# A change to a kernel

A Trainium2 kernel in Tile for eight cores. Each change is traced through the code before it is run; then its result is given, and at the end why.

## The inputs

From the reference program:

~~~python
kernel_name = 'mk_xattn_ffn_d2_seqx_r8_1f18a5'
~~~

The reference program's inputs, by name, type and shape, before any split over the cores:

~~~text
x: bfloat16 [8, 128, 128]
ctx_768: bfloat16 [8, 128, 96]
L0_xattn_Wq: bfloat16 [128, 128]
L0_xattn_bq: bfloat16 [128]
L0_xattn_Wkv: bfloat16 [256, 96]
L0_xattn_bkv: bfloat16 [256]
L0_xattn_Wo: bfloat16 [128, 128]
L0_xattn_bo: bfloat16 [128]
L0_ffn_router_w: bfloat16 [8, 128]
L0_ffn_expert_fc: bfloat16 [8, 128, 512]
L0_ffn_expert_proj: bfloat16 [8, 128, 512]
L1_xattn_Wq: bfloat16 [128, 128]
L1_xattn_bq: bfloat16 [128]
L1_xattn_Wk: bfloat16 [96, 128]
L1_xattn_bk: bfloat16 [128]
L1_xattn_Wv: bfloat16 [96, 128]
L1_xattn_bv: bfloat16 [128]
L1_xattn_Wo: bfloat16 [128, 128]
L1_xattn_bo: bfloat16 [128]
L1_ffn_Wg: bfloat16 [128, 8]
L1_ffn_bg: bfloat16 [8]
L1_ffn_W1: bfloat16 [8, 128, 256]
L1_ffn_b1: bfloat16 [8, 256]
L1_ffn_W2: bfloat16 [8, 256, 128]
L1_ffn_b2: bfloat16 [8, 128]
~~~

## The kernel

This version passes the check below.

~~~python
import math
import concourse.tile as tile
from concourse import bass, mybir
BF = mybir.dt.bfloat16
F32 = mybir.dt.float32
U32 = mybir.dt.uint32
ALU = mybir.AluOpType
ACT = mybir.ActivationFunctionType
AX = mybir.AxisListType
ENG = mybir.EngineType
WARM = True
def input_shard_spec():
    b = ("core_a", "core_b", "hbm")
    return {"x": (b, None, None), "ctx_768": (b, None, None)}
def kernel(tc, ins, outs):
    nc = tc.nc
    out = outs[0]
    pe, dve, act, pool = nc.tensor, nc.vector, nc.scalar, nc.gpsimd
    mm = pe.matmul
    with (
        tc.sbuf_pool(name="sb", bufs=1) as sb,
        tc.sbuf_pool(name="wk", bufs=2) as wk,
        tc.psum_pool(name="pbig", bufs=3) as pbig,
        tc.psum_pool(name="psm", bufs=2) as psm,
        tc.psum_pool(name="pacc", bufs=2) as pacc,
        tc.psum_pool(name="pdum", bufs=1) as pdum,
        tc.manual_schedule(engines={ENG.PE, ENG.DVE, ENG.Activation, ENG.Pool, ENG.SP}),
    ):
        def T(shape, dt, name):
            return sb.tile(shape, dt, name=name)
        def small(shape, dt, name):
            return psm.tile(shape, dt, name=name, tag="small")
        def bank(shape, name):
            return pbig.tile(shape, F32, name=name, tag="big")
        ident = T([128, 128], BF, "ident")
        ones = T([128, 512], BF, "ones")
        eps = T([128, 1], F32, "eps")
        iota8 = T([128, 8], F32, "iota8")
        v1 = [T([128, 16, 9], BF, f"v1_{i}") for i in range(2)]
        wkp = [T([96, 4, 136], BF, f"wkp{i}") for i in range(2)]
        bkp = [T([1, 4, 136], BF, f"bkp{i}") for i in range(2)]
        e8 = T([8, 8, 128], BF, "e8")
        xs = T([128, 128], BF, "xs")
        ctx = T([128, 96], BF, "ctx")
        wkv = T([128, 2, 96], BF, "wkv")
        wq0 = T([128, 128], BF, "wq0")
        wo0 = T([128, 128], BF, "wo0")
        rw = T([8, 128], BF, "rw")
        fc = T([128, 8, 512], BF, "fc")
        proj = T([128, 8, 512], BF, "proj")
        wq1 = T([128, 128], BF, "wq1")
        wk1 = T([96, 128], BF, "wk1")
        wv1 = T([96, 128], BF, "wv1")
        wo1 = T([128, 128], BF, "wo1")
        wg = T([128, 8], BF, "wg")
        w1 = T([128, 8, 256], BF, "w1")
        w2 = T([128, 8, 2, 128], BF, "w2")
        b1 = T([8, 256], BF, "b1")
        row = T([1, 2048 + 64], BF, "row")
        ROW = {}
        off = 0
        for n, w in (("L0_xattn_bkv", 256), ("L0_xattn_bq", 128), ("L0_xattn_bo", 128), ("L1_xattn_bk", 128), ("L1_xattn_bv", 128),
                     ("L1_xattn_bq", 128), ("L1_xattn_bo", 128), ("L1_ffn_bg", 8), ("L1_ffn_b2", 1024)):
            ROW[n] = row[0:1, off:off + w]
            off += w
        def ldrow(n):
            src = ins[n][:] if len(ins[n].shape) == 1 else ins[n][:].flatten()
            nc.sync.dma_start(out=ROW[n], in_=src.unsqueeze(0))
        nc.sync.dma_start(out=xs[:], in_=ins["x"][0])
        act.dma_start(out=ctx[:], in_=ins["ctx_768"][0])
        nc.sync.dma_start(out=wkv[:], in_=ins["L0_xattn_Wkv"].rearrange("(a p) c -> p a c", p=128))
        act.dma_start(out=wq0[:], in_=ins["L0_xattn_Wq"][:, :])
        act.preload_act_table_set("natural_log_exp_and_others")
        ldrow("L0_xattn_bkv")
        ldrow("L0_xattn_bq")
        nc.sync.dma_start(out=wo0[:], in_=ins["L0_xattn_Wo"][:, :])
        ldrow("L0_xattn_bo")
        nc.sync.dma_start(out=rw[:], in_=ins["L0_ffn_router_w"][:, :])
        nc.sync.dma_start(out=wk1[:], in_=ins["L1_xattn_Wk"][:, :])
        nc.sync.dma_start(out=wv1[:], in_=ins["L1_xattn_Wv"][:, :])
        ldrow("L1_xattn_bk")
        ldrow("L1_xattn_bv")
        nc.sync.dma_start(out=wq1[:], in_=ins["L1_xattn_Wq"][:, :])
        ldrow("L1_xattn_bq")
        ldrow("L1_xattn_bo")
        nc.sync.dma_start(out=wo1[:], in_=ins["L1_xattn_Wo"][:, :])
        nc.sync.dma_start(out=wg[:], in_=ins["L1_ffn_Wg"][:, :])
        ldrow("L1_ffn_bg")
        nc.sync.dma_start(out=b1[:], in_=ins["L1_ffn_b1"][:, :])
        ldrow("L1_ffn_b2")
        dve.memset(ones[:], 1.0)
        pool.memset(ident[:], 1.0)
        pool.affine_select(out=ident[:], in_=ident[:], compare_op=ALU.is_equal, fill=0.0, base=0,
                           pattern=[[-1, 128]], channel_multiplier=1)
        dve.memset(eps[:], 1e-5)
        for i in range(2):
            dve.memset(wkp[i][:], 0.0)
            dve.memset(bkp[i][:], 0.0)
            dve.memset(v1[i][:, :, 8:9], 1.0)
        for e in range(0, 8, 2):
            pool.dma_start(out=proj[:, e:e + 2], in_=ins["L0_ffn_expert_proj"][e:e + 2].rearrange("e d h -> d e h"))
        for e in range(0, 8, 2):
            pool.dma_start(out=fc[:, e:e + 2], in_=ins["L0_ffn_expert_fc"][e:e + 2].rearrange("e d h -> d e h"))
        def lhs_pad(t, v):
            f = t.rearrange("c v k -> c (v k)")
            return f[:, 128 * v:128 * v + 128]
        dum = pdum.tile([128, 512], F32, name="dum")
        def warm(n, w=128):
            if WARM:
                for _ in range(n):
                    mm(dum[:, 0:w], lhsT=ones[:, 0:128], rhs=ones[:, 0:w], start=True, stop=True)
        def transpose_ps(src, rows, cols, name="tp"):
            ps = small([cols, rows], BF, name)
            pe.transpose(ps[:], src, ident[:rows, :rows])
            return ps
        def copy(eng, out_, in_):
            if eng is act:
                act.copy(out=out_, in_=in_)
            else:
                eng.tensor_copy(out=out_, in_=in_)
        def transpose(src, rows, cols, name, eng=dve):
            ps = transpose_ps(src, rows, cols)
            dst = T([cols, rows], BF, name)
            copy(eng, dst[:], ps[:])
            return dst
        def stats(src):
            st = wk.tile([128, 6], F32, name="st", tag="st")
            dve.bn_stats(out=st[:], in_=src)
            mv = wk.tile([128, 2], F32, name="mv", tag="mv")
            dve.bn_aggr(out=mv[:], in_=st[:])
            lg = wk.tile([128, 1], F32, name="lg", tag="lg")
            act.activation(lg[:], mv[:, 1:2], ACT.Ln, bias=eps[:])
            rs = wk.tile([128, 1], F32, name="rs", tag="rs")
            act.activation(rs[:], lg[:], ACT.Exp, scale=-0.5)
            return mv, rs
        def normalize(src, mv, rs, name):
            xn = T([128, 128], BF, "xn" + name)
            dve.tensor_scalar(out=xn[:], in0=src, scalar1=mv[:, 0:1], scalar2=rs[:], op0=ALU.subtract, op1=ALU.mult)
            return transpose(xn[:], 128, 128, "xT" + name)
        def keys(i, bk):
            kps = bank([128, 4, 128], "kps")
            for v in range(4):
                mm(kps[:, v], lhsT=lhs_pad(wkp[i][:], v), rhs=ctxT[:], start=True, stop=False)
                mm(kps[:, v], lhsT=lhs_pad(bkp[i][:], v), rhs=ones[0:1, 0:128], start=False, stop=True)
            k = T([128, 4, 128], BF, f"kexp{i}")
            act.copy(out=k[:].rearrange("r v m -> r (v m)"), in_=kps[:].rearrange("r v m -> r (v m)"))
            return k
        def values(i, w, b, eng):
            vps = small([128, 16, 8], F32, "vps")
            mm(vps[:], lhsT=ctxT[:], rhs=w, start=True, stop=False)
            mm(vps[:], lhsT=ones[0:1, 0:128], rhs=b, start=False, stop=True)
            copy(eng, v1[i][:, :, 0:8], vps[:])
        warm(8, 512)
        mv, rs = stats(xs[:])
        ctxT = transpose(ctx[:], 128, 96, "ctxT", act)
        ps = small([96, 2, 128], BF, "tp2")
        for a in range(2):
            pe.transpose(ps[:, a], wkv[:, a], ident[:])
        wkvh = ps[:].rearrange("c a (h k j) -> c (a h) k j", h=8, k=2)
        def pad_dst(t):
            return t.rearrange("c v (q k) -> c v q k", k=8)[:, :, 0:16:4, :]
        act.copy(out=pad_dst(wkp[0][:]), in_=wkvh[:, :, 0, :].rearrange("c (p v) j -> c v p j", v=4))
        wv0 = T([96, 16, 8], BF, "wv0")
        act.copy(out=wv0[:], in_=wkvh[:, :, 1, :])
        bkv = ROW["L0_xattn_bkv"].rearrange("o (h k j) -> o h k j", h=16, k=2)
        pool.tensor_copy(out=pad_dst(bkp[0][:]), in_=bkv[:, :, 0, :].rearrange("o (p v) j -> o v p j", v=4))
        ps = transpose_ps(wq0[:], 128, 128)
        wq0T = T([128, 128], BF, "wq0T")
        xT = normalize(xs[:], mv, rs, "0")
        dve.tensor_copy(out=wq0T[:], in_=ps[:])
        kexp0 = keys(0, None)
        values(0, wv0[:].rearrange("c h j -> c (h j)"), bkv[:, :, 1, :], act)
        tasks = []
        def bg(n=1):
            for _ in range(min(n, len(tasks))):
                tasks.pop(0)()
        projT = T([128, 8, 4, 128], BF, "projT")
        def proj_task(e, eng):
            def f():
                p_ = small([128, 4, 128], BF, "tpp")
                for c in range(4):
                    pe.transpose(p_[:, c], proj[:, e, c * 128:(c + 1) * 128], ident[:])
                copy(eng, projT[:, e].rearrange("h c d -> h (c d)"), p_[:].rearrange("h c d -> h (c d)"))
            return f
        def attention(xT, wqT, bq, kexp, v, hook):
            qps = small([128, 128], F32, "qps")
            mm(qps[:], lhsT=bq, rhs=ones[0:1, 0:128], start=True, stop=False)
            mm(qps[:], lhsT=wqT, rhs=xT[:], start=False, stop=True)
            q = wk.tile([128, 128], BF, name="q", tag="q")
            dve.tensor_copy(out=q[:], in_=qps[:])
            O = pacc.tile([128, 16, 9], F32, name="O", tag="acc")
            def scores(p):
                S = bank([128, 4, 128], "S")
                r = slice(32 * p, 32 * p + 32)
                for i in range(4):
                    mm(S[:, i], lhsT=kexp[r, i, :], rhs=q[r, :], start=True, stop=True)
                return S
            S = [scores(0), scores(1)]
            PT = []
            for p in range(4):
                pt = wk.tile([128, 512], BF, name="PT", tag="PT", bufs=4)
                act.activation(pt[:], S[p][:].rearrange("k v q -> k (v q)"), ACT.Exp, scale=1.0 / math.sqrt(8.0))
                PT.append(pt)
                if p + 2 < 4:
                    S.append(scores(p + 2))
                hook(p)
                if p:
                    av(O, PT[p - 1], v, p - 1)
            av(O, PT[3], v, 3)
            rec = wk.tile([128, 16], F32, name="rec", tag="rec")
            dve.reciprocal(out=rec[:], in_=O[:, :, 8])
            On = wk.tile([128, 16, 8], BF, name="On", tag="On")
            dve.tensor_tensor(out=On[:], in0=O[:, :, 0:8], in1=rec[:].unsqueeze(2).to_broadcast([128, 16, 8]), op=ALU.mult)
            return On
        def av(O, pt, v, p):
            for i in range(4):
                mm(O[:, 4 * p + i, :], lhsT=pt[:, i * 128:(i + 1) * 128], rhs=v[:, 4 * p + i, :], start=True, stop=True)
        tasks += [proj_task(e, dve) for e in range(5)]
        wo0T = T([128, 128], BF, "wo0T")
        rwT = T([128, 8], BF, "rwT")
        def hook0(p):
            if p == 0:
                copy(dve, wo0T[:], transpose_ps(wo0[:], 128, 128)[:])
                copy(dve, rwT[:], transpose_ps(rw[:], 8, 128)[:])
            bg(1)
        On = attention(xT, wq0T[:], ROW["L0_xattn_bq"], kexp0, v1[0], hook0)
        x1 = pacc.tile([128, 128], F32, name="x1", tag="acc")
        mm(x1[:], lhsT=ident[:], rhs=xs[:], start=True, stop=False)
        mm(x1[:], lhsT=ones[0:1, 0:128], rhs=ROW["L0_xattn_bo"], start=False, stop=False)
        oT = transpose(On[:].rearrange("q h j -> q (h j)"), 128, 128, "oT0")
        mm(x1[:], lhsT=oT[:], rhs=wo0T[:], start=False, stop=True)
        bg(5)
        tasks += [proj_task(e, act) for e in range(5, 8)]
        bg(2)
        mv, rs = stats(x1[:])
        xT = normalize(x1[:], mv, rs, "1")
        acc = wk.tile([128, 128], F32, name="acc", tag="xacc", bufs=3)
        act.copy(out=acc[:], in_=x1[:])
        bg(1)
        lg0 = T([128, 8], F32, "lg0")
        m80 = T([128, 8], F32, "m80")
        i80 = T([128, 8], U32, "i80")
        oh = T([128, 8], F32, "oh")
        pool.iota(iota8[:], pattern=[[1, 8]], base=0, channel_multiplier=0, allow_small_or_imprecise_dtypes=True)
        def up0(e):
            h = bank([128, 4, 128], "h")
            for c in range(4):
                mm(h[:, c], lhsT=fc[:, e, c * 128:(c + 1) * 128], rhs=xT[:], start=True, stop=True)
            return h
        hs = {0: up0(0)}
        lps = small([128, 8], F32, "lps")
        mm(lps[:], lhsT=xT[:], rhs=rwT[:], start=True, stop=True)
        hs[1] = up0(1)
        dve.tensor_copy(out=lg0[:], in_=lps[:])
        dve.max(out=m80[:], in_=lg0[:])
        dve.max_index(out=i80[:], in_max=m80[:], in_values=lg0[:])
        i80f = T([128, 1], F32, "i80f")
        dve.tensor_copy(out=i80f[:], in_=i80[:, 0:1])
        sq = {}
        o2 = {}
        def act0(e):
            r = wk.tile([128, 512], BF, name="r", tag="r", bufs=4)
            act.activation(r[:], hs[e][:].rearrange("h c t -> h (c t)"), ACT.Relu)
            s = wk.tile([128, 512], BF, name="s", tag="s", bufs=4)
            (pool if e in (1, 3, 5) else dve).tensor_tensor(out=s[:], in0=r[:], in1=r[:], op=ALU.mult)
            sq[e] = s
        def down0(e):
            o2[e] = pacc.tile([128, 128], F32, name="o2", tag="acc")
            for c in range(4):
                mm(o2[e][:], lhsT=sq[e][:, c * 128:(c + 1) * 128], rhs=projT[:, e, c], start=c == 0, stop=c == 3)
        order = list(range(8))
        acc_ = [acc]
        def comb0(e):
            n = wk.tile([128, 128], F32, name="nacc", tag="xacc", bufs=3)
            dve.scalar_tensor_tensor(out=n[:], in0=o2[e][:], scalar=oh[:, e:e + 1], in1=acc_[0][:], op0=ALU.mult, op1=ALU.add)
            acc_[0] = n
        for e in range(8):
            act0(e)
            if e == 0:
                dve.tensor_scalar(out=oh[:], in0=iota8[:], scalar1=i80f[:], scalar2=None, op0=ALU.is_equal)
            if e + 2 < 8:
                hs[e + 2] = up0(e + 2)
            if e >= 1:
                down0(e - 1)
            if e >= 2:
                comb0(e - 2)
        down0(7)
        comb0(6)
        comb0(7)
        x2 = acc_[0]
        pool.tensor_copy(out=pad_dst(wkp[1][:]), in_=wk1[:].rearrange("c (p v j) -> c v p j", p=4, v=4))
        pool.tensor_copy(out=pad_dst(bkp[1][:]), in_=ROW["L1_xattn_bk"].rearrange("c (p v j) -> c v p j", p=4, v=4))
        pool.dma_start(out=w1[:], in_=ins["L1_ffn_W1"].rearrange("e d h -> d e h"))
        pool.dma_start(out=w2[:], in_=ins["L1_ffn_W2"].rearrange("e (h c) d -> h e c d", c=2))
        pool.tensor_copy(out=e8[:], in_=ident[0:8, 0:8].unsqueeze(2).to_broadcast([8, 8, 128]))
        values(1, wv1[:], ROW["L1_xattn_bv"], act)
        kexp1 = keys(1, None)
        mv, rs = stats(x2[:])
        xT = normalize(x2[:], mv, rs, "2")
        On = attention(xT, wq1[:], ROW["L1_xattn_bq"], kexp1, v1[1], lambda p: None)
        act.preload_act_table_set("natural_log_exp_and_others")
        y = pacc.tile([128, 128], F32, name="y", tag="acc")
        mm(y[:], lhsT=ones[0:1, 0:128], rhs=ROW["L1_xattn_bo"], start=True, stop=False)
        oT = transpose(On[:].rearrange("q h j -> q (h j)"), 128, 128, "oT1")
        mm(y[:], lhsT=oT[:], rhs=wo1[:], start=False, stop=True)
        x3 = T([128, 128], F32, "x3")
        dve.tensor_tensor(out=x3[:], in0=y[:], in1=x2[:], op=ALU.add)
        mv, rs = stats(x3[:])
        act.preload_act_table(ACT.Gelu)
        def bias1(k):
            h = bank([128, 2, 2, 128], "h1")
            for c in range(2):
                mm(h[:, c], lhsT=b1[:, c::2], rhs=e8[:, 2 * k:2 * k + 2, :], start=c == 0, stop=False, skip_group_check=True)
            return h
        hb = [bias1(0), bias1(1), bias1(2)]
        xT = normalize(x3[:], mv, rs, "3")
        def up1(k):
            for c in range(2):
                for j in range(2):
                    mm(hb[k][:, c, j], lhsT=w1[:, 2 * k + j, c::2], rhs=xT[:], start=False, stop=c == 1 and j == 1, skip_group_check=True)
        up1(0)
        lps = small([128, 8], F32, "lps")
        mm(lps[:], lhsT=xT[:], rhs=wg[:], start=True, stop=False)
        mm(lps[:], lhsT=ones[0:1, 0:128], rhs=ROW["L1_ffn_bg"], start=False, stop=True)
        up1(1)
        up1(2)
        m8 = T([128, 8], F32, "m81")
        i8 = T([128, 8], U32, "i81")
        lg1 = T([128, 8], F32, "lg1")
        nm = T([128, 1], F32, "nm")
        th = T([128, 8], F32, "th")
        dve.tensor_copy(out=lg1[:], in_=lps[:])
        dve.max(out=m8[:], in_=lg1[:])
        dve.tensor_scalar(out=nm[:], in0=m8[:, 0:1], scalar1=-0.1, scalar2=None, op0=ALU.mult)
        gl = {}
        def gelu(k):
            g_ = wk.tile([128, 2, 2, 128], BF, name="gl", tag="r", bufs=4)
            act.activation(g_[:].rearrange("h a b t -> h (a b t)"), hb[k][:].rearrange("h a b t -> h (a b t)"), ACT.Gelu)
            gl[k] = g_
        gelu(0)
        act.activation(th[:], lg1[:], ACT.Tanh, scale=0.1, bias=nm[:])
        dve.max_index(out=i8[:], in_max=m8[:], in_values=lg1[:])
        i8f = T([128, 2], F32, "i8f")
        dve.tensor_copy(out=i8f[:], in_=i8[:, 0:2])
        mk = T([128, 8], F32, "mk")
        mk2 = T([128, 8], F32, "mk2")
        dve.tensor_scalar(out=mk[:], in0=iota8[:], scalar1=i8f[:, 0:1], scalar2=None, op0=ALU.is_equal)
        dve.tensor_scalar(out=th[:], in0=th[:], scalar1=-1.0, scalar2=1.0, op0=ALU.mult, op1=ALU.add)
        dve.scalar_tensor_tensor(out=mk2[:], in0=iota8[:], scalar=i8f[:, 1:2], in1=mk[:], op0=ALU.is_equal, op1=ALU.add)
        ex = T([128, 8], F32, "ex")
        dve.reciprocal(out=ex[:], in_=th[:])
        dve.tensor_scalar(out=ex[:], in0=ex[:], scalar1=2.0, scalar2=-1.0, op0=ALU.mult, op1=ALU.add)
        ge = T([128, 8], F32, "ge")
        dve.tensor_tensor(out=ge[:], in0=ex[:], in1=mk2[:], op=ALU.mult)
        zz = T([128, 1], F32, "zz")
        sm = T([128, 1], F32, "sm")
        dn = T([128, 1], F32, "dn")
        acc_ = [None]
        dps = {}
        def down1(e):
            k, j = divmod(e, 2)
            o = pacc.tile([128, 128], F32, name="o2", tag="acc")
            mm(o[:], lhsT=ones[0:1, 0:128], rhs=ROW["L1_ffn_b2"][:, 128 * e:128 * e + 128], start=True, stop=False)
            for c in range(2):
                mm(o[:], lhsT=gl[k][:, c, j], rhs=w2[:, e, c], start=False, stop=c == 1)
            dps[e] = o
        def comb1(e):
            n = wk.tile([128, 128], F32, name="nacc", tag="xacc", bufs=3)
            if e:
                dve.scalar_tensor_tensor(out=n[:], in0=dps[e][:], scalar=ge[:, e:e + 1], in1=acc_[0][:], op0=ALU.mult, op1=ALU.add)
            else:
                dve.tensor_scalar(out=n[:], in0=dps[e][:], scalar1=ge[:, 0:1], scalar2=None, op0=ALU.mult)
            acc_[0] = n
        for k in range(4):
            if k:
                gelu(k)
            if k == 1:
                hb.append(bias1(3))
                up1(3)
            down1(2 * k)
            down1(2 * k + 1)
            comb1(2 * k)
            comb1(2 * k + 1)
            if k == 0:
                dve.tensor_reduce(out=zz[:], in_=ex[:], axis=AX.X, op=ALU.add)
                dve.tensor_reduce(out=sm[:], in_=ge[:], axis=AX.X, op=ALU.add)
                dve.scalar_tensor_tensor(out=dn[:], in0=zz[:], scalar=1e-9, in1=sm[:], op0=ALU.mult, op1=ALU.add)
                dve.reciprocal(out=dn[:], in_=dn[:])
        mine = T([128, 128], BF, "mine")
        dve.scalar_tensor_tensor(out=mine[:], in0=acc_[0][:], scalar=dn[:], in1=x3[:], op0=ALU.mult, op1=ALU.add)
        every = T([128, 8, 128], BF, "every")
        with tc.collective(replica_groups=[list(range(8))], shared_outs=[every[:]], sems=1) as cc:
            (recv,) = cc.sems
            cc.remote_dma_broadcast_einops(every[:], mine[:], remote_sem=recv, repeat="R p f -> S p R f")
            cc.wait_inc(recv, 16, acquire=[every[:]])
        nc.sync.dma_start(out=out.rearrange("b t d -> t b d"), in_=every[:])
~~~

## The check

Each version is built for the chip and then run in the instruction-level simulator with its race detector on. The run must end, and the outputs must be finite and agree with the reference within bounds. A version can fail by a data race, a semaphore race, a deadlock, NaN or inf, wrong values, a read of memory that it has not written, or a refusal by the build. The simulator fills memory that was never written with NaN and refuses most reads of bytes that still belong to an earlier tile. Tile gives a tile its slot at its first write; tiles of one tag take their slots in the order in which the code first writes them, while other ready work may be reordered; a deadlock over slots is found when the kernel is built.

## Change 1, to the kernel above

~~~diff
--- before.py
+++ after.py
@@ -69,9 +69,9 @@
         nc.sync.dma_start(out=xs[:], in_=ins["x"][0])
         act.dma_start(out=ctx[:], in_=ins["ctx_768"][0])
         nc.sync.dma_start(out=wkv[:], in_=ins["L0_xattn_Wkv"].rearrange("(a p) c -> p a c", p=128))
-        act.dma_start(out=wq0[:], in_=ins["L0_xattn_Wq"][:, :])
+        ldrow("L0_xattn_bkv")
+        nc.sync.dma_start(out=wq0[:], in_=ins["L0_xattn_Wq"][:, :])
         act.preload_act_table_set("natural_log_exp_and_others")
-        ldrow("L0_xattn_bkv")
         ldrow("L0_xattn_bq")
         nc.sync.dma_start(out=wo0[:], in_=ins["L0_xattn_Wo"][:, :])
         ldrow("L0_xattn_bo")
@@ -88,7 +88,8 @@
         ldrow("L1_ffn_bg")
         nc.sync.dma_start(out=b1[:], in_=ins["L1_ffn_b1"][:, :])
         ldrow("L1_ffn_b2")
-        dve.memset(ones[:], 1.0)
+        dve.memset(ones[:, 0:128], 1.0)
+        dve.memset(ones[:, 128:512], 1.0)
         pool.memset(ident[:], 1.0)
         pool.affine_select(out=ident[:], in_=ident[:], compare_op=ALU.is_equal, fill=0.0, base=0,
                            pattern=[[-1, 128]], channel_multiplier=1)
@@ -106,7 +107,7 @@
             return f[:, 128 * v:128 * v + 128]
         dum = pdum.tile([128, 512], F32, name="dum")
         def warm(n, w=128):
-            if WARM:
+            if WARM and n > 0:
                 for _ in range(n):
                     mm(dum[:, 0:w], lhsT=ones[:, 0:128], rhs=ones[:, 0:w], start=True, stop=True)
         def transpose_ps(src, rows, cols, name="tp"):
@@ -140,8 +141,9 @@
         def keys(i, bk):
             kps = bank([128, 4, 128], "kps")
             for v in range(4):
-                mm(kps[:, v], lhsT=lhs_pad(wkp[i][:], v), rhs=ctxT[:], start=True, stop=False)
-                mm(kps[:, v], lhsT=lhs_pad(bkp[i][:], v), rhs=ones[0:1, 0:128], start=False, stop=True)
+                mm(kps[:, v], lhsT=lhs_pad(wkp[i][:], v), rhs=ctxT[:], start=v == 0, stop=False, skip_group_check=True)
+            for v in range(4):
+                mm(kps[:, v], lhsT=lhs_pad(bkp[i][:], v), rhs=ones[0:1, 0:128], start=False, stop=v == 3, skip_group_check=True)
             k = T([128, 4, 128], BF, f"kexp{i}")
             act.copy(out=k[:].rearrange("r v m -> r (v m)"), in_=kps[:].rearrange("r v m -> r (v m)"))
             return k
@@ -150,9 +152,10 @@
             mm(vps[:], lhsT=ctxT[:], rhs=w, start=True, stop=False)
             mm(vps[:], lhsT=ones[0:1, 0:128], rhs=b, start=False, stop=True)
             copy(eng, v1[i][:, :, 0:8], vps[:])
-        warm(8, 512)
+        warm(21)
         mv, rs = stats(xs[:])
-        ctxT = transpose(ctx[:], 128, 96, "ctxT", act)
+        ctxT = transpose(ctx[:], 128, 96, "ctxT")
+        warm(1)
         ps = small([96, 2, 128], BF, "tp2")
         for a in range(2):
             pe.transpose(ps[:, a], wkv[:, a], ident[:])
@@ -163,12 +166,13 @@
         wv0 = T([96, 16, 8], BF, "wv0")
         act.copy(out=wv0[:], in_=wkvh[:, :, 1, :])
         bkv = ROW["L0_xattn_bkv"].rearrange("o (h k j) -> o h k j", h=16, k=2)
-        pool.tensor_copy(out=pad_dst(bkp[0][:]), in_=bkv[:, :, 0, :].rearrange("o (p v) j -> o v p j", v=4))
-        ps = transpose_ps(wq0[:], 128, 128)
-        wq0T = T([128, 128], BF, "wq0T")
+        warm(4)
         xT = normalize(xs[:], mv, rs, "0")
-        dve.tensor_copy(out=wq0T[:], in_=ps[:])
+        dve.tensor_copy(out=pad_dst(bkp[0][:]), in_=bkv[:, :, 0, :].rearrange("o (p v) j -> o v p j", v=4))
+        warm(1)
+        wq0T = transpose(wq0[:], 128, 128, "wq0T")
         kexp0 = keys(0, None)
+        warm(2)
         values(0, wv0[:].rearrange("c h j -> c (h j)"), bkv[:, :, 1, :], act)
         tasks = []
         def bg(n=1):
@@ -182,12 +186,13 @@
                     pe.transpose(p_[:, c], proj[:, e, c * 128:(c + 1) * 128], ident[:])
                 copy(eng, projT[:, e].rearrange("h c d -> h (c d)"), p_[:].rearrange("h c d -> h (c d)"))
             return f
-        def attention(xT, wqT, bq, kexp, v, hook):
+        def attention(xT, wqT, bq, kexp, v, hook, fill):
             qps = small([128, 128], F32, "qps")
-            mm(qps[:], lhsT=bq, rhs=ones[0:1, 0:128], start=True, stop=False)
-            mm(qps[:], lhsT=wqT, rhs=xT[:], start=False, stop=True)
+            mm(qps[:], lhsT=wqT, rhs=xT[:], start=True, stop=False)
+            mm(qps[:], lhsT=bq, rhs=ones[0:1, 0:128], start=False, stop=True)
             q = wk.tile([128, 128], BF, name="q", tag="q")
             dve.tensor_copy(out=q[:], in_=qps[:])
+            warm(3)
             O = pacc.tile([128, 16, 9], F32, name="O", tag="acc")
             def scores(p):
                 S = bank([128, 4, 128], "S")
@@ -195,15 +200,16 @@
                 for i in range(4):
                     mm(S[:, i], lhsT=kexp[r, i, :], rhs=q[r, :], start=True, stop=True)
                 return S
-            S = [scores(0), scores(1)]
+            S = [scores(0), scores(1), scores(2)]
             PT = []
             for p in range(4):
                 pt = wk.tile([128, 512], BF, name="PT", tag="PT", bufs=4)
                 act.activation(pt[:], S[p][:].rearrange("k v q -> k (v q)"), ACT.Exp, scale=1.0 / math.sqrt(8.0))
                 PT.append(pt)
-                if p + 2 < 4:
-                    S.append(scores(p + 2))
+                if p == 1:
+                    S.append(scores(3))
                 hook(p)
+                warm(fill[p])
                 if p:
                     av(O, PT[p - 1], v, p - 1)
             av(O, PT[3], v, 3)
@@ -223,38 +229,42 @@
                 copy(dve, wo0T[:], transpose_ps(wo0[:], 128, 128)[:])
                 copy(dve, rwT[:], transpose_ps(rw[:], 8, 128)[:])
             bg(1)
-        On = attention(xT, wq0T[:], ROW["L0_xattn_bq"], kexp0, v1[0], hook0)
+        On = attention(xT, wq0T[:], ROW["L0_xattn_bq"], kexp0, v1[0], hook0, (0, 0, 0, 0))
         x1 = pacc.tile([128, 128], F32, name="x1", tag="acc")
         mm(x1[:], lhsT=ident[:], rhs=xs[:], start=True, stop=False)
         mm(x1[:], lhsT=ones[0:1, 0:128], rhs=ROW["L0_xattn_bo"], start=False, stop=False)
+        pool.tensor_copy(out=pad_dst(wkp[1][:]), in_=wk1[:].rearrange("c (p v j) -> c v p j", p=4, v=4))
+        pool.tensor_copy(out=pad_dst(bkp[1][:]), in_=ROW["L1_xattn_bk"].rearrange("c (p v j) -> c v p j", p=4, v=4))
+        pool.iota(iota8[:], pattern=[[1, 8]], base=0, channel_multiplier=0, allow_small_or_imprecise_dtypes=True)
+        kexp1 = keys(1, None)
         oT = transpose(On[:].rearrange("q h j -> q (h j)"), 128, 128, "oT0")
+        values(1, wv1[:], ROW["L1_xattn_bv"], act)
         mm(x1[:], lhsT=oT[:], rhs=wo0T[:], start=False, stop=True)
-        bg(5)
-        tasks += [proj_task(e, act) for e in range(5, 8)]
+        tasks.append(proj_task(5, act))
+        bg(1)
+        mv, rs = stats(x1[:])
+        tasks += [proj_task(e, act) for e in (6, 7)]
         bg(2)
-        mv, rs = stats(x1[:])
+        warm(8)
         xT = normalize(x1[:], mv, rs, "1")
         acc = wk.tile([128, 128], F32, name="acc", tag="xacc", bufs=3)
         act.copy(out=acc[:], in_=x1[:])
-        bg(1)
-        lg0 = T([128, 8], F32, "lg0")
         m80 = T([128, 8], F32, "m80")
         i80 = T([128, 8], U32, "i80")
+        i80f = T([128, 1], F32, "i80f")
         oh = T([128, 8], F32, "oh")
-        pool.iota(iota8[:], pattern=[[1, 8]], base=0, channel_multiplier=0, allow_small_or_imprecise_dtypes=True)
         def up0(e):
             h = bank([128, 4, 128], "h")
             for c in range(4):
                 mm(h[:, c], lhsT=fc[:, e, c * 128:(c + 1) * 128], rhs=xT[:], start=True, stop=True)
             return h
-        hs = {0: up0(0)}
+        hs = {0: up0(0), 1: up0(1)}
         lps = small([128, 8], F32, "lps")
         mm(lps[:], lhsT=xT[:], rhs=rwT[:], start=True, stop=True)
-        hs[1] = up0(1)
-        dve.tensor_copy(out=lg0[:], in_=lps[:])
-        dve.max(out=m80[:], in_=lg0[:])
-        dve.max_index(out=i80[:], in_max=m80[:], in_values=lg0[:])
-        i80f = T([128, 1], F32, "i80f")
+        hs[2] = up0(2)
+        bg(1)
+        dve.max(out=m80[:], in_=lps[:])
+        dve.max_index(out=i80[:], in_max=m80[:], in_values=lps[:])
         dve.tensor_copy(out=i80f[:], in_=i80[:, 0:1])
         sq = {}
         o2 = {}
@@ -265,21 +275,21 @@
             (pool if e in (1, 3, 5) else dve).tensor_tensor(out=s[:], in0=r[:], in1=r[:], op=ALU.mult)
             sq[e] = s
         def down0(e):
-            o2[e] = pacc.tile([128, 128], F32, name="o2", tag="acc")
+            if e % 4 == 0:
+                o2[e // 4] = pacc.tile([128, 4, 128], F32, name="o2", tag="acc")
             for c in range(4):
-                mm(o2[e][:], lhsT=sq[e][:, c * 128:(c + 1) * 128], rhs=projT[:, e, c], start=c == 0, stop=c == 3)
-        order = list(range(8))
+                mm(o2[e // 4][:, e % 4], lhsT=sq[e][:, c * 128:(c + 1) * 128], rhs=projT[:, e, c], start=c == 0, stop=c == 3)
         acc_ = [acc]
         def comb0(e):
             n = wk.tile([128, 128], F32, name="nacc", tag="xacc", bufs=3)
-            dve.scalar_tensor_tensor(out=n[:], in0=o2[e][:], scalar=oh[:, e:e + 1], in1=acc_[0][:], op0=ALU.mult, op1=ALU.add)
+            dve.scalar_tensor_tensor(out=n[:], in0=o2[e // 4][:, e % 4], scalar=oh[:, e:e + 1], in1=acc_[0][:], op0=ALU.mult, op1=ALU.add)
             acc_[0] = n
         for e in range(8):
             act0(e)
             if e == 0:
                 dve.tensor_scalar(out=oh[:], in0=iota8[:], scalar1=i80f[:], scalar2=None, op0=ALU.is_equal)
-            if e + 2 < 8:
-                hs[e + 2] = up0(e + 2)
+            if e + 3 < 8:
+                hs[e + 3] = up0(e + 3)
             if e >= 1:
                 down0(e - 1)
             if e >= 2:
@@ -288,32 +298,44 @@
         comb0(6)
         comb0(7)
         x2 = acc_[0]
-        pool.tensor_copy(out=pad_dst(wkp[1][:]), in_=wk1[:].rearrange("c (p v j) -> c v p j", p=4, v=4))
-        pool.tensor_copy(out=pad_dst(bkp[1][:]), in_=ROW["L1_xattn_bk"].rearrange("c (p v j) -> c v p j", p=4, v=4))
         pool.dma_start(out=w1[:], in_=ins["L1_ffn_W1"].rearrange("e d h -> d e h"))
         pool.dma_start(out=w2[:], in_=ins["L1_ffn_W2"].rearrange("e (h c) d -> h e c d", c=2))
         pool.tensor_copy(out=e8[:], in_=ident[0:8, 0:8].unsqueeze(2).to_broadcast([8, 8, 128]))
-        values(1, wv1[:], ROW["L1_xattn_bv"], act)
-        kexp1 = keys(1, None)
         mv, rs = stats(x2[:])
+        x2h = T([128, 128], BF, "x2h")
+        x2l = T([128, 128], BF, "x2l")
+        pool.tensor_copy(out=x2h[:], in_=x2[:])
+        pool.tensor_tensor(out=x2l[:], in0=x2[:], in1=x2h[:], op=ALU.subtract)
+        warm(22)
         xT = normalize(x2[:], mv, rs, "2")
-        On = attention(xT, wq1[:], ROW["L1_xattn_bq"], kexp1, v1[1], lambda p: None)
-        act.preload_act_table_set("natural_log_exp_and_others")
+        warm(2)
+        On = attention(xT, wq1[:], ROW["L1_xattn_bq"], kexp1, v1[1], lambda p: None, (6, 6, 6, 6))
         y = pacc.tile([128, 128], F32, name="y", tag="acc")
         mm(y[:], lhsT=ones[0:1, 0:128], rhs=ROW["L1_xattn_bo"], start=True, stop=False)
-        oT = transpose(On[:].rearrange("q h j -> q (h j)"), 128, 128, "oT1")
-        mm(y[:], lhsT=oT[:], rhs=wo1[:], start=False, stop=True)
-        x3 = T([128, 128], F32, "x3")
-        dve.tensor_tensor(out=x3[:], in0=y[:], in1=x2[:], op=ALU.add)
-        mv, rs = stats(x3[:])
-        act.preload_act_table(ACT.Gelu)
-        def bias1(k):
-            h = bank([128, 2, 2, 128], "h1")
+        mm(y[:], lhsT=ident[:], rhs=x2h[:], start=False, stop=False)
+        mm(y[:], lhsT=ident[:], rhs=x2l[:], start=False, stop=False)
+        def bias1(k, pl=None):
+            h = pl.tile([128, 2, 2, 128], F32, name="dum") if pl else bank([128, 2, 2, 128], "h1")
             for c in range(2):
                 mm(h[:, c], lhsT=b1[:, c::2], rhs=e8[:, 2 * k:2 * k + 2, :], start=c == 0, stop=False, skip_group_check=True)
             return h
-        hb = [bias1(0), bias1(1), bias1(2)]
-        xT = normalize(x3[:], mv, rs, "3")
+        def bias2(k):
+            o = pacc.tile([128, 4, 128], F32, name="o2", tag="acc")
+            mm(o[:], lhsT=ones[0:1, 0:128], rhs=ROW["L1_ffn_b2"][:, 512 * k:512 * k + 512], start=True, stop=False, skip_group_check=True)
+            return o
+        hb = [bias1(0)]
+        oT = transpose(On[:].rearrange("q h j -> q (h j)"), 128, 128, "oT1")
+        hb.append(bias1(1))
+        mm(y[:], lhsT=oT[:], rhs=wo1[:], start=False, stop=True)
+        mv, rs = stats(y[:])
+        act.preload_act_table(ACT.Gelu)
+        x3 = T([128, 128], F32, "x3")
+        hb.append(bias1(2))
+        o2 = [bias2(0)]
+        warm(8)
+        xT = normalize(y[:], mv, rs, "3")
+        act.copy(out=x3[:], in_=y[:])
+        hb.append(bias1(3, pdum))
         def up1(k):
             for c in range(2):
                 for j in range(2):
@@ -324,59 +346,55 @@
         mm(lps[:], lhsT=ones[0:1, 0:128], rhs=ROW["L1_ffn_bg"], start=False, stop=True)
         up1(1)
         up1(2)
+        up1(3)
+        o2.append(bias2(1))
         m8 = T([128, 8], F32, "m81")
         i8 = T([128, 8], U32, "i81")
+        i8f = T([128, 2], F32, "i8f")
         lg1 = T([128, 8], F32, "lg1")
         nm = T([128, 1], F32, "nm")
         th = T([128, 8], F32, "th")
-        dve.tensor_copy(out=lg1[:], in_=lps[:])
-        dve.max(out=m8[:], in_=lg1[:])
-        dve.tensor_scalar(out=nm[:], in0=m8[:, 0:1], scalar1=-0.1, scalar2=None, op0=ALU.mult)
+        mk = T([128, 8], F32, "mk")
+        mk2 = T([128, 8], F32, "mk2")
+        ex = T([128, 8], F32, "ex")
+        ge = T([128, 8], F32, "ge")
+        zz = T([128, 1], F32, "zz")
+        sm = T([128, 1], F32, "sm")
+        dn = T([128, 1], F32, "dn")
         gl = {}
         def gelu(k):
             g_ = wk.tile([128, 2, 2, 128], BF, name="gl", tag="r", bufs=4)
             act.activation(g_[:].rearrange("h a b t -> h (a b t)"), hb[k][:].rearrange("h a b t -> h (a b t)"), ACT.Gelu)
             gl[k] = g_
         gelu(0)
+        dve.tensor_copy(out=lg1[:], in_=lps[:])
+        dve.max(out=m8[:], in_=lg1[:])
+        dve.tensor_scalar(out=nm[:], in0=m8[:, 0:1], scalar1=-0.1, scalar2=None, op0=ALU.mult)
         act.activation(th[:], lg1[:], ACT.Tanh, scale=0.1, bias=nm[:])
         dve.max_index(out=i8[:], in_max=m8[:], in_values=lg1[:])
-        i8f = T([128, 2], F32, "i8f")
         dve.tensor_copy(out=i8f[:], in_=i8[:, 0:2])
-        mk = T([128, 8], F32, "mk")
-        mk2 = T([128, 8], F32, "mk2")
         dve.tensor_scalar(out=mk[:], in0=iota8[:], scalar1=i8f[:, 0:1], scalar2=None, op0=ALU.is_equal)
         dve.tensor_scalar(out=th[:], in0=th[:], scalar1=-1.0, scalar2=1.0, op0=ALU.mult, op1=ALU.add)
         dve.scalar_tensor_tensor(out=mk2[:], in0=iota8[:], scalar=i8f[:, 1:2], in1=mk[:], op0=ALU.is_equal, op1=ALU.add)
-        ex = T([128, 8], F32, "ex")
         dve.reciprocal(out=ex[:], in_=th[:])
         dve.tensor_scalar(out=ex[:], in0=ex[:], scalar1=2.0, scalar2=-1.0, op0=ALU.mult, op1=ALU.add)
-        ge = T([128, 8], F32, "ge")
         dve.tensor_tensor(out=ge[:], in0=ex[:], in1=mk2[:], op=ALU.mult)
-        zz = T([128, 1], F32, "zz")
-        sm = T([128, 1], F32, "sm")
-        dn = T([128, 1], F32, "dn")
         acc_ = [None]
-        dps = {}
         def down1(e):
             k, j = divmod(e, 2)
-            o = pacc.tile([128, 128], F32, name="o2", tag="acc")
-            mm(o[:], lhsT=ones[0:1, 0:128], rhs=ROW["L1_ffn_b2"][:, 128 * e:128 * e + 128], start=True, stop=False)
             for c in range(2):
-                mm(o[:], lhsT=gl[k][:, c, j], rhs=w2[:, e, c], start=False, stop=c == 1)
-            dps[e] = o
+                mm(o2[e // 4][:, e % 4], lhsT=gl[k][:, c, j], rhs=w2[:, e, c], start=False, stop=c == 1, skip_group_check=True)
         def comb1(e):
             n = wk.tile([128, 128], F32, name="nacc", tag="xacc", bufs=3)
+            o = o2[e // 4][:, e % 4]
             if e:
-                dve.scalar_tensor_tensor(out=n[:], in0=dps[e][:], scalar=ge[:, e:e + 1], in1=acc_[0][:], op0=ALU.mult, op1=ALU.add)
+                dve.scalar_tensor_tensor(out=n[:], in0=o, scalar=ge[:, e:e + 1], in1=acc_[0][:], op0=ALU.mult, op1=ALU.add)
             else:
-                dve.tensor_scalar(out=n[:], in0=dps[e][:], scalar1=ge[:, 0:1], scalar2=None, op0=ALU.mult)
+                dve.tensor_scalar(out=n[:], in0=o, scalar1=ge[:, 0:1], scalar2=None, op0=ALU.mult)
             acc_[0] = n
         for k in range(4):
             if k:
                 gelu(k)
-            if k == 1:
-                hb.append(bias1(3))
-                up1(3)
             down1(2 * k)
             down1(2 * k + 1)
             comb1(2 * k)
~~~

### Trace

1. The diff, hunk by hunk.
 - Loads: `L0_xattn_bkv` is loaded earlier, and `wq0` moves from the act queue to sync.
 - `ones` is memset in two column ranges. `warm` gains `n > 0`.
 - `keys`: one `start` for the bank `kps` (tag "big"), with the bias matmuls in a second loop.
 - Prologue: `warm(21)` and others on `dum`; the `ctxT` copy goes to dve, the `bkp[0]` copy goes from pool to dve, and `wq0T` goes through `transpose`.
 - `attention`: `qps` order swapped, three `scores` up front, new `fill`.
 - After attention 0: `keys(1)`, `values(1)`, the pool copies and `iota8` move here; tasks are redistributed.
 - Router 0: `lg0` removed, `dve.max` and `max_index` read PSUM `lps`; three `up0` up front.
 - `down0`/`comb0`: four experts per `[128, 4, 128]` tile of tag "acc".
 - Layer 1: `x2h`/`x2l` are added into `y`; one table preload is removed; `x3` is copied from `y`.
 - `bias1(3, pdum)` takes the bank of `dum`; `bias2`, `down1` and `comb1` work on two four-expert banks.

2. Loads and memsets. Every `ROW` slice and `wq0` is still written once before use. The two memsets together cover columns 0:512, and every `warm` and bias matmul reads only 0:128. This closes.

3. `keys`. Does v=1 with `start=False` add onto stale data? The Trainium skill's PSUM page states that `first_mm` clears the written bits of the whole 2 KiB bank in the quadrants written. The v=0 matmul writes 128 partitions, so all four quadrants are cleared. v=1, 2, 3 therefore overwrite their own columns and set bits. The second loop then adds `bkp` onto set bits in all four column ranges. `[128,4,128]` F32 is exactly one bank, so no neighbour is involved. The values equal the old ones.

4. Tag "big", 3 slots, in first-write order: kps0, S0, S1, S2, S3, kps1, h0..h7, S0'..S3', h1_0, h1_1, h1_2. Does any tile wait on a reader written later in the code?
 - S2 needs kps0: `act.copy` into kexp0 comes earlier.
 - S3, written at `p == 1`, needs S0: exp of p=0 comes earlier.
 - kps1 needs S1, h0 needs S2, h1 needs S3: all four exps are earlier. h2 needs kps1, already copied.
 - h3 at e=0 needs h0: `act0(0)` precedes `hs[e + 3] = up0(e + 3)`. At e=4, h7 needs h4, read by `act0(4)` just before.
 - S0' needs h5 and S2' needs h7, both read in the loop. h1_0, h1_1 and h1_2 need S1', S2' and S3', whose exps are earlier.
 No reader lies behind its successor's first write.

5. Tag "small", 2 slots. ctx `tp` is copied at once. `tp2` is read by two act copies before `wq0T`'s transpose takes its slot. `vps`, `qps` and the `tpp` tiles are copied where they are made. The open case is `lps` of router 0: `bg(1)` writes a `tpp` before `dve.max` reads `lps`. That `tpp` takes the other slot, that of the xT1 transpose, already copied by dve. The next small tile, for xT2, comes after both reads of `lps`. No wait points forward.

6. Task count. Five are queued; hook0 pops four. `tasks.append(proj_task(5, act))` and `bg(1)` pop task 4. Adding 6 and 7 gives [5,6,7]; `bg(2)` leaves 7, and the `bg(1)` after `up0(2)` pops it. All eight `projT` blocks are written before `down0` reads them.

7. Tag "acc", 2 slots, in order: O, x1, o2[0], o2[1], O', y, bias2(0), bias2(1).
 - o2[0] needs O: `On` is done. o2[1], at e=4, needs x1: `act.copy(out=acc...)` and the normalize are earlier.
 - O' needs o2[0]: comb0(0..3) are earlier. y needs o2[1]: comb0(7) is earlier.
 - bias2(0) needs O': its `rec` and `On` reads are inside `attention`, earlier.
 - bias2(1) needs y: stats, normalize and `act.copy(out=x3...)` are all earlier, and `o2.append(bias2(1))` follows `up1(3)`.
 PE stalls there on act, and that act copy needs the finished `y` and the dve reads of `y` written before it. No cycle.

8. `down0` values. Does expert 1's `start=True` harm expert 0's result in the same bank? Expert 0's four matmuls are complete in PE order before it; only bits are cleared, data remains. Expert 1's c=1..3 add only in its own columns, whose bits c=0 set. For e=6, `o2[1][:, 2]` is written and then read by comb0(6) at the same index. comb0 on dve and the next `down0` on PE share a bank: they touch one tile, and Tile serializes same-bank pairs of two engines within a tensor. This closes without a collision.

9. `bias2` and `down1`. `mm(o[:], ... 512 * k:512 * k + 512 ...)` with start writes all 512 columns and sets their bits. Expert e sits at 128·(e%4) in bank e//4, matching offset 128e of the 1024-wide row; e=5 gives bank 1, columns 128:256, row 640. `down1` adds with `start=False`; no other start touches those banks. The comb1 reads are ordered as in step 8.

10. `bias1(3, pdum)`. Would this take a ninth bank? 3+2+2+1 already fill the eight. `T` returns `sb.tile(shape, dt, name=name)` without a tag in a bufs=1 pool, and many of those tiles live together, so the name serves as the tag. The new tile is named "dum" and shares the one slot. The last `warm(8)` precedes it, and nothing touches the old `dum` after. Its c=0 matmul clears the bank, c=1 overwrites, and `up1(3)` adds. `gelu(3)` reads `hb[3]`.

11. `y`. The pool writes `x2h`, then `x2l = x2 - x2h`, both SBUF, each core on its own partitions, with Tile placing the waits. `y` accumulates bo, x2h, x2l and later oT·wo1; between them PE writes only other banks. The residual keeps about 16 bits, a small loss. `stats(y)`, the normalize and the x3 copy read PSUM legally. The act copy and the dve normalize read one bank, but of one tile, so they are serialized.

12. Router 0. `dve.max` takes one PSUM input. `max_index` takes `in_max` from SBUF and `in_values` from PSUM; the PSUM page exempts the FIND_INDEX pair from its one-PSUM-input limit, and here only one is in PSUM anyway. `i80f` and `iota8` are written before `oh`.

13. Removed preload. After attention 1, act runs Ln and Exp for `stats(y)`. The set loaded at the start holds exp and ln; only copies and Relu, filler in every set, come between. The Gelu preload follows `stats(y)`. The later copy of `y` is filler as well.

14. Leftover names. `dps`, `order` and `lg0` have no remaining reader. `o2` becomes a list only after the last `comb0`. x2's slot in "xacc" is released after the pool, stats and normalize reads. The s tiles (bufs=4): s[4] needs `down0(0)`, written at e=1. `wkp[1]`, `bkp[1]` and `v1[1]` are prepared before their use.

15. Weighing. No forward slot wait, lost written bit or wrong index was found. The riskiest new access is `bias1(3, pdum)` reusing the bank of `dum`, closed by the absence of any `warm` after it and by the name "dum". Next is `down1` onto `bias2`'s bank, closed by its single `start=True`. The forecast is a pass.

Verdict before the run: it passes the check (chance of passing: 90 in 100).

### Result

The version passed the check.

## Why change 1 passed

A near version read memory that it had not written, or went out of bounds:

~~~text
concourse.bass_interp.WorkerFailure: Worker process crashed during simulation: 1 (exit code 1), 2 (exit code 1), 3 (exit code 1), 4 (exit code 1), 5 (exit code 1), 6 (exit code 1), 7 (exit code 1), 8 (exit code 1)
Worker 1 raised RuntimeError: Attempt to read data for sbuf tensor projT_257 (id: 44) accessed memory that's uninitialized
(The other workers' errors are in this exception's `raised`, and on stderr.)
~~~

From that version to this one:

~~~diff
--- before.py
+++ after.py
@@ -245,6 +245,6 @@
         mv, rs = stats(x1[:])
         tasks += [proj_task(e, act) for e in (6, 7)]
-        bg(1)
-        warm(12)
+        bg(2)
+        warm(8)
         xT = normalize(x1[:], mv, rs, "1")
         acc = wk.tile([128, 128], F32, name="acc", tag="xacc", bufs=3)
~~~

The change could most easily have broken in the hand-kept task queue that fills `projT`. Five tasks are queued and `hook0` runs `bg(1)` four times, so task 4 is left. `tasks.append(proj_task(5, act))` and `bg(1)` run task 4. Adding 6 and 7 makes [5, 6, 7]; `bg(2)` runs 5 and 6, and the `bg(1)` after `up0(2)` runs 7. No later `bg` exists, so the queue must be empty there, and it is. Each of the eight blocks of `projT` is written before `down0(e)` uses `projT[:, e, c]` as `rhs`.

The near version has `bg(1)` in place of `bg(2)`. It runs 5 there and 6 after `up0(2)`; task 7 never runs. `down0(7)` then reads `projT[:, 7, c]`, which nothing wrote. The message names `projT_257` as uninitialized but not the block; block 7 follows from the count. The differing `warm(12)` writes only `dum` and plays no part.

The deciding rule is in the code: a task left in `tasks` emits no instruction, so no scheduling or semaphore can supply the write. The message shows that the simulator refuses such a read. In the kernel before the change, `bg(5)`, `bg(2)` and `bg(1)` drained tasks 4 to 7.

The trace in hindsight. The forecast was right, and step 6 decided it: its recount gives the queues [4], [4, 5], [5, 6, 7], [7] and then empty. Step 10 rested on a guess about the builder, that the name of a tile serves as its tag, so `bias1(3, pdum)` shares the one slot of `dum`. The pass settles that the build found room for that tile, and that the slot orders of steps 4, 5 and 7 hold no deadlock. It also settles for the simulator that `max_index` may read `lps` from PSUM and that the single `start` per bank in steps 3 and 9 gives values within bounds. The chip itself was not run.

To carry over. Where a change redistributes queued closures among calls that pop a fixed number, count the queue after each append and pop, and check that it is empty before the first read of the last block those closures write.
